# A change to a kernel

A Trainium2 kernel in raw Bass. Each change is traced through the code before it is run; then its result is given, and at the end why.

## The inputs

From the reference program:

~~~python
kernel_name = 'mk_gnn_preln_d4_gnn_r16_60fa2c'
~~~

The reference program's inputs, by name, type and shape:

~~~text
x: float32 [6250, 16]
src: int32 [206250]
dst: int32 [206250]
edge_attr_16: float32 [206250, 16]
edge_attr_8: float32 [206250, 8]
edge_type_90: int32 [206250]
L0_gnn_W1: float32 [16, 32]
L0_gnn_b1: float32 [32]
L0_gnn_W2: float32 [32, 16]
L0_gnn_b2: float32 [16]
L1_gnn_W_msg: float32 [16, 256]
L1_gnn_b_msg: float32 [256]
L1_gnn_W_attn: float32 [16, 256]
L1_gnn_b_attn: float32 [256]
L2_gnn_Ws: float32 [16, 16]
L2_gnn_Wa: float32 [1, 48]
L2_gnn_weight: float32 [30, 16, 16]
L2_gnn_w_comp: float32 [90, 30]
L3_gnn_root_w: float32 [16, 16]
L3_gnn_root_b: float32 [16]
L3_gnn_edge_w: float32 [8, 256]
L3_gnn_edge_b: float32 [256]
~~~

## The kernel

This version passes the check below. Parts that the changes do not touch are left out, as marked.

~~~python
import concourse.bass as bass
from concourse import mybir
from contextlib import ExitStack
N, E, F = 6250, 206250, 16
P = 125
C = E // P
J = N // P
R = 90
NB = 30
D8 = 8
BL = 50
NBL = C // BL
HALF = (NBL - 1) // 2
B1 = 10
NB1 = C // B1
THIRD = NB1 // 3
GROUPS = (3, 3, 3, 1)
SUB = 33
SUBW = C // SUB
MAXES = 2 * B1 - 1
CH = F * F
ROW = 3 * CH
AR = 35200
KX = 6 * F + 3
TW = F + 1
K9 = D8 + 1
PW = F * K9
BIG = 1e38
FAR = 1.0e6
EPS = 1e-5
NARROW = ("conv1", "conv2", "rel", "nn")
WIDTH = {"conv1": F, "conv2": F, "rel": 2 * F, "nn": F}
GROW = {"conv1": F, "conv2": F, "rel": TW, "nn": PW}
PICKED = NARROW
ROOTS = ("deg", "ln1", "ln2", "ln3", "ln4")
PARTS = 3
LANES = 8
NG = (J + LANES - 1) // LANES
Q4 = 4
CHUNKS = {"conv1": (3, 3), "conv2": (4, 3), "rel": (3, 3), "nn": (3, 3)}
NQ = {L: sum(c) for L, c in CHUNKS.items()}
XP = {L: Q4 * n for L, n in NQ.items()}
NP = {L: BL - n for L, n in XP.items()}
TRI = 3
NTRI = XP["nn"] // TRI
NPAIR = XP["rel"] // 2
HC = XP["rel"] // 2
PUTS = {"conv1": 1, "conv2": 1, "rel": 2, "nn": 0}
QW = Q4 * P
def graph_layers(nc, A, out):
    f32, i32, bf16, fp16 = mybir.dt.float32, mybir.dt.int32, mybir.dt.bfloat16, mybir.dt.float16
    ALU, ACT, AX = mybir.AluOpType, mybir.ActivationFunctionType, mybir.AxisListType
    X = AX.X
    ctx = ExitStack()
    with ctx:
        def sb(name, shape, dt=f32):
            return ctx.enter_context(nc.sbuf_tensor(name, shape, dt))
        def dram(name, shape, dt=f32):
            return nc.dram_tensor(name, shape, dt).ap()
        sems = {}
        def S(name):
            if name not in sems:
                sems[name] = ctx.enter_context(nc.semaphore(name))
            return sems[name]
        def pooled(L):
            return NP[L]
        def total(L, key):
            nq = NQ[L]
            codes = 48 if L == "rel" else 32
            return {"g0": 16 * pooled(L) * (HALF + 1), "g1": 16 * pooled(L) * HALF,
                    "r0": 16 * (HALF + 1), "r1": 16 * HALF, "run": NBL, "hg": 16, "hs": 16,
                    "ns": 16 * J, "merged": 1, "tt": 1, "cs": 1, "cb": 1,
                    "code0": codes * (HALF + 1), "code1": codes * HALF, "tb": 1,
                    "oh": 2 * NBL, "acc": nq * NBL, "mk": nq * NBL,
                    "sum": nq * NBL, "put": PUTS[L] * NBL}[key]
        def upto(L, key, value):
            return value + sum(total(M, key) for M in NARROW[:NARROW.index(L)])
# ... lines 78 to 99 left out
        ident = sb("ident", [128, 128])
# ... lines 101 to 114 left out
        TB = sb("TB", [P, PARTS, J * F], bf16)
# ... lines 116 to 124 left out
        arena = sb("arena", [128, AR])
        def ar(a, n):
            return arena[0:P, a:a + n]
        SR = ar(22400, 2 * BL * 2 * F)
        EA = ar(25600, 2 * BL * F)
        def one_hots(L, ats):
            return [ar(at, NG * q * QW // 2).bitcast(bf16).rearrange("p (g c) -> p g c", g=NG)
                    for at, q in zip(ats, CHUNKS[L])]
        def codes(L, ats):
            return [arena[:, at:at + XP[L] * P // 2].bitcast(fp16) for at in ats]
        def masks(at):
            return arena[:, at:at + 3 * QW].rearrange("p (s c) -> p s c", s=3)
        GC = ar(0, 2 * BL * F).rearrange("p (s t w) -> p s t w", s=2, t=BL)
        GR = ar(0, 2 * NP["rel"] * TW).rearrange("p (s t w) -> p s t w", s=2, t=NP["rel"])
        HW = ar(900, BL * TW).rearrange("p (t w) -> p t w", t=BL)
        HS = ar(1760, 2 * XP["rel"] * TW).rearrange("p (s t w) -> p s t w", s=2, t=XP["rel"])
        TR2 = ar(4940, HC * CH)
        OT = [arena[0:R, at:at + HC * P // 2].bitcast(bf16) for at in (8012, 8762)]
        TI = [arena[:, at:at + XP["rel"] * P // 2].bitcast(fp16) for at in (30100, 31600)]
        GN = ar(0, 2 * NP["nn"] * PW).rearrange("p (s t w) -> p s t w", s=2, t=NP["nn"])
        GB = {"conv1": GC, "conv2": GC, "rel": GR, "nn": GN}
# ... lines 146 to 149 left out
        V = ar(2580, BL * TW)
        MR = V[:, 0:BL * F].rearrange("p (t c) -> p t c", t=BL)
        SC2 = V[:, BL * F:BL * TW]
        TM = ar(8988, XP["nn"] * PW)
        MN = ar(12444, BL * F).rearrange("p (t c) -> p t c", t=BL)
        E9 = ar(13244, 2 * BL * K9).rearrange("p (s t k) -> p s t k", s=2, k=K9)
        OH = {"conv1": one_hots("conv1", (7250, 16000)), "conv2": one_hots("conv2", (7250, 16000)),
              "rel": one_hots("rel", (9520, 14770)), "nn": one_hots("nn", (14144, 27200))}
        PI = {"conv1": codes("conv1", (27200, 28950)), "conv2": codes("conv2", (27200, 28950)),
              "rel": codes("rel", (20020, 25600)), "nn": codes("nn", (19394, 20894))}
        LI = {"conv1": codes("conv1", (30700, 32450)), "conv2": codes("conv2", (30700, 32450)),
              "rel": codes("rel", (27100, 28600)), "nn": codes("nn", (24000, 32450))}
        MK = {"conv1": masks(1600), "conv2": masks(1600), "rel": masks(3440), "nn": masks(7488)}
        o = 0
        XS = ar(o, 3 * B1 * ROW).rearrange("p (s a t c) -> p s a t c", s=3, a=3, t=B1); o += 3 * B1 * ROW
        GH = ar(o, 3 * B1 * F).rearrange("p (s t f) -> p s t f", s=3, t=B1); o += 3 * B1 * F
        XT = arena[0:KX, o:o + 3 * B1 * P // 2].bitcast(bf16).rearrange("p (s c) -> p s c", s=3); o += 3 * B1 * P // 2
        W6 = arena[0:KX, o:o + CH].bitcast(bf16); o += CH
        KR = ar(o, 3 * 2 * B1).rearrange("p (s t k) -> p s t k", s=3, k=2); o += 6 * B1
        neg = ar(o, P); o += P
        DC = ar(o, CH); o += CH
        SC = ar(o, 2 * CH).rearrange("p (a c) -> p a c", a=2); o += 2 * CH
        CT = arena[:, o:o + 6 * P].rearrange("p (a c) -> p a c", a=6); o += 6 * P
        YT = arena[:, o:o + 6 * 126].rearrange("p (a c) -> p a c", a=6); o += 6 * 126
        FT = arena[:, o:o + 4 * P].rearrange("p (a c) -> p a c", a=4); o += 4 * P
        CB = ar(o, ROW); o += ROW
        HG = ar(o, ROW); o += ROW
        HM = ar(o, 3 * CH).rearrange("p (a c) -> p a c", a=3); o += 3 * CH
        W1F = arena[0:F + 1, o:o + 2 * CH]; o += 2 * CH
        W1R = arena[0:F + 1, o:o + 2 * CH]; o += 2 * CH
        W1B = arena[0:F + 1, o:o + 3 * CH].bitcast(bf16).rearrange("p (a c) -> p a c", a=3); o += 3 * CH
        assert o <= AR, o
        NODE = ar(0, 2 * 5 * ROW).rearrange("p (s j c) -> p s j c", s=2, j=5)
        o = 0
        dsti = ar(o, C).bitcast(i32); o += C
        prevd = ar(o, C).bitcast(i32); o += C
        typi = ar(o, C).bitcast(i32); o += C
        wide = ar(o, J * P); o += J * P
# ... lines 188 to 196 left out
        CQ = 15
# ... lines 198 to 200 left out
        TR = arena[0:P, 0:4 * R * TW].rearrange("p (s c) -> p s c", s=4)
        TP = arena[0:P, 0:J * (PW + F)].rearrange("p (j c) -> p j c", j=J)
        HT32 = arena[0:2 * F, 0:J * P]
        XN = ar(8000, J * 48).bitcast(bf16).rearrange("p (j k) -> p j k", k=6 * F)
        NT6 = arena[0:6 * F, 10500:10500 + J * P // 2].bitcast(bf16)
        WR6 = arena[0:6 * F, 13700:13700 + R * TW // 2].bitcast(bf16)
        WRB = arena[0:F, 14500:14500 + 3 * R * TW // 2].bitcast(bf16).rearrange("p (a c) -> p a c", a=3)
        NS = ar(20000, J * 2 * F)
        nodeT = arena[0:F, 22000:22000 + J * P]
        PS = ctx.enter_context(nc.psum_tensor("PS", [128, 4096], f32))
# ... lines 211 to 227 left out
        def nodes(t):
            return t.rearrange("(p j) f -> p (j f)", p=P)
        def edges(t):
            return t.rearrange("(p c) -> p c", p=P)
        def edges_w(t):
            return t.rearrange("(p c) f -> p (c f)", p=P)
        def flat(t):
            return t.rearrange("p j f -> p (j f)")
        ea16 = edges_w(A["edge_attr_16"])
        ea8 = edges_w(A["edge_attr_8"])
        def blocks(step, half, fori):
            step(0, 0, 0, True)
            step(1, 1, 0, True)
            with fori(1, half) as k:
                step(2 * k, 0, k, False)
                step(2 * k + 1, 1, k, False)
            step(2 * half, 0, half, False)
        def lagged(step, half, fori):
            step(0, 0, 0, True, None)
            step(1, 1, 0, True, (0, 0, 0, True))
            step(2, 0, 1, False, (1, 1, 0, True))
            with fori(1, half - 1) as k:
                step(2 * k + 1, 1, k, False, (2 * k, 0, k, False))
                step(2 * k + 2, 0, k + 1, False, (2 * k + 1, 1, k, False))
            step(2 * half - 1, 1, half - 1, False, (2 * half - 2, 0, half - 1, False))
            step(2 * half, 0, half, False, (2 * half - 1, 1, half - 1, False))
        def wide_dma(eng, to, of, sem):
            for a, b in ((0, 112), (112, P)):
                eng.dma_start(to[a:b], of[a:b]).then_inc(S(sem), 16)
        def triples(step, fori):
            for s in range(3):
                step(s, s, 0, True)
            with fori(1, THIRD) as k:
                for s in range(3):
                    step(3 * k + s, s, k, False)
        block = ctx.enter_context(nc.Block())
        @block.sync
        def _(sp):
# ... lines 266 to 350 left out
            for n, part in enumerate((0, 1, 2, 0, 1, 0)):
                sp.dma_start(W6[n * F:(n + 1) * F, :], W1B[0:F, part, :]).then_inc(S("l_w6"), 16)
            for part in range(3):
                sp.dma_start(W6[6 * F + part:6 * F + part + 1, :], W1B[F:F + 1, part, :]).then_inc(S("l_w6"), 16)
            sp.wait_ge(S("wrel"), 1)
            sp.dma_start(d_w.rearrange("a r o -> r a o"), small[0:R, 640:896].rearrange("r (a o) -> r a o", a=F))\
# ... lines 357 to 365 left out
            sp.wait_ge(S("x6_1"), 16 * (5 * HALF + 2))
            def features(b, s):
                sp.dma_start(XT[:, s, :], d_x6[:, bass.ds(b * (B1 * P), B1 * P)]).then_inc(S(f"soft_x{s}"), 16)
            def flags(b, s):
                sp.dma_start(KR[:, s], edges_w(d_kr)[:, bass.ds(b * (2 * B1), 2 * B1)].rearrange("p (t k) -> p t k", k=2))\
                    .then_inc(S(f"soft_k{s}"), 16)
            def put(b, s, a, t, n):
                wide_dma(sp, edges_w(d_soft[a])[:, bass.ds(b * (B1 * CH) + t * CH, n * CH)],
                         XS[:, s, a, t:t + n, :].rearrange("p t c -> p (t c)"), f"soft_s{s}")
            def store(b, s, done):
                sp.wait_ge(S("soft_sum"), (B1 - 1) * b + B1 // 2)
                put(b, s, 1, 0, B1 // 2)
                put(b, s, 2, 0, B1 // 2)
                put(b, s, 0, 0, B1)
                sp.wait_ge(S("soft_done"), done)
                put(b, s, 1, B1 // 2, B1 // 2)
                put(b, s, 2, B1 // 2, B1 // 2)
            def soft(b, s, k, first, last=False):
                if not last:
                    if not first or s == 2:
                        sp.wait_ge(S("soft_mm"), 4 * (b - 1))
                    features(b + 1, (s + 1) % 3)
                if not first:
                    sp.wait_ge(S("soft_done"), b - 2)
                flags(b, s)
                if not first or s == 2:
                    store(b - 2, (s + 1) % 3, b - 1)
            features(0, 0)
            for s in range(3):
                soft(s, s, 0, True)
            with sp.Fori(1, THIRD - 1) as k:
                for s in range(3):
                    soft(3 * k + s, s, k, False)
            for s in range(3):
                soft(NB1 - 3 + s, s, THIRD - 1, False, s == 2)
            store(NB1 - 2, 1, NB1 - 1)
            store(NB1 - 1, 2, NB1)
            sp.wait_ge(S("wk_parts"), 3)
            for n, part in enumerate((0, 1, 2, 0, 1, 0)):
                sp.dma_start(WR6[n * F:(n + 1) * F, :], WRB[:, part, :]).then_inc(S("l_w6"), 16)
            for j in range(J):
# ... lines 407 to 421 left out
        def _(gp):
            gp.memset(prevd[0:1, 0:1], -1)
            gp.memset(head_pos[:, :], 0).then_inc(S("pw"), 1)
            gp.iota(qi[:, :], pattern=[[1, J]], base=0, channel_multiplier=J).then_inc(S("iota"), 1)
            gp.memset(ident[:, :], 0.0).then_inc(S("id"), 1)
            gp.wait_ge(S("id"), 1)
            gp.affine_select(out=ident[:, :], in_=ident[:, :], compare_op=ALU.not_equal, fill=1.0,
# ... lines 429 to 431 left out
            def gather(dst, table, index, sem):
                gp.indirect_dma_start(out=dst, out_offset=None, in_=table,
                                      in_offset=bass.IndirectOffsetOnAxis(ap=index, axis=0)).then_inc(S(sem), 16)
            def scatter(table, index, src, sem):
                gp.indirect_dma_start(out=table, out_offset=bass.IndirectOffsetOnAxis(ap=index, axis=0), in_=src,
                                      in_offset=None, bounds_check=table.shape[0] - 1, oob_is_err=False).then_inc(S(sem), 16)
            gp.wait_ge(S("q1"), 1)
            gp.wait_ge(S("d_sub"), 16)
# ... lines 440 to 471 left out
            gp.wait_ge(S("tab_conv2"), 16)
            narrow("conv2")
            gp.wait_ge(S("tab_soft"), 16)
            for b in range(NB1):
                s = b % 3
                if b >= 3:
                    gp.wait_ge(S("soft_prod"), 4 * (b - 2))
                for t in range(B1):
                    gather(GH[:, s, t, :], d_feat, srci[:, b * B1 + t:b * B1 + t + 1], f"soft_g{s}")
            for s in range(3):
                gp.wait_ge(S(f"soft_s{s}"), 160 * THIRD)
            for a in range(3):
                gather(HG[:, a * CH:(a + 1) * CH], d_soft[a], head_pos[:, :], "soft_hg")
# ... lines 485 to 501 left out
        def _(act):
            def store_runs(L):
                w = WIDTH[L]
                run = edges_w(d_run[L])
                return lambda b, s: act.dma_start(run[:, bass.ds(b * (BL * w), BL * w)],
                                                  SR[:, s * BL * w:(s + 1) * BL * w]).then_inc(S(f"n_r{s}"), 16)
            act.wait_ge(S("l_dst"), 32)
            act.dma_start(first_dst[:, :], edges(A["dst"])[:, 0:1], allow_slow_non_contiguous=True).then_inc(S("l_fd"), 16)
            def root(name):
                act.wait_ge(S("root_var"), ROOTS.index(name) + 1)
                act.activation(st2[:, :], st1[:, :], ACT.Sqrt).then_inc(S("root_std"), 1)
# ... lines 513 to 520 left out
            def put(L, b, s):
                act.wait_ge(S("n_sum"), upto(L, "sum", NQ[L] * (b + 1)))
                act.activation(GC[:, s, NP[L]:BL, :], PS[0:P, 3584:3584 + XP[L] * F].rearrange("p (t f) -> p t f", f=F),
                               ACT.Copy).then_inc(S("n_put"), 1)
            def pooled_rows(b, s, k, first):
                act.wait_ge(S(f"n_g{s}"), upto("rel", f"g{s}", 16 * NP["rel"] * (k + 1)))
                if not (first and s == 0):
                    act.wait_ge(S("n_run"), upto("rel", "run", b))
                act.activation(HW[:, 0:NP["rel"], :], GR[:, s], ACT.Copy).then_inc(S("n_gc"), 1)
            def put_half(b, s, first, c):
                act.wait_ge(S("n_sum"), upto("rel", "sum", NQ["rel"] * b + CHUNKS["rel"][0] * (c + 1)))
                if not first:
                    act.wait_ge(S("n_run"), upto("rel", "run", b - 1))
                act.activation(HS[:, s, c * HC:(c + 1) * HC, :],
                               PS[0:P, 3584 + c * HC * TW:3584 + (c + 1) * HC * TW].rearrange("p (t f) -> p t f", f=TW),
                               ACT.Copy).then_inc(S("n_put"), 1)
            def edge_rows(b, s, k, first):
                act.wait_ge(S(f"ea_{s}"), 16 * (HALF + 1 - s) + 16 * (k + 1))
                if not first:
                    act.wait_ge(S("n_run"), upto("nn", "run", b - 1))
                act.activation(E9[:, s, :, 0:D8], EA[:, s * BL * D8:(s + 1) * BL * D8].rearrange("p (t k) -> p t k", k=D8),
                               ACT.Copy).then_inc(S("n_e9"), 1)
            def x6_out(b, s, k, first, g):
                i = 5 * s + g
                act.wait_ge(S("x6_tr"), 5 * b + g + 1)
                if not first or i >= 2:
                    act.wait_ge(S(f"x6_{i % 2}"), 80 * k + 16 * (i // 2))
                bank = PS[0:KX, (i % 2) * 1024:(i % 2) * 1024 + B1 * 64].bitcast(bf16)\
                    .rearrange("p (t c) -> p t c", t=B1)
                act.activation(X6T[:, i % 2, :].rearrange("p (t c) -> p t c", t=B1), bank[:, :, 0:P],
                               ACT.Copy).then_inc(S("x6_ev"), 1)
                act.wait_ge(S("x6_ev"), 5 * b + g + 1)
                act.dma_start(d_x6[:, bass.ds(b * (BL * P) + g * (B1 * P), B1 * P)], X6T[:, i % 2, :])\
                    .then_inc(S(f"x6_{i % 2}"), 16)
            def picked(L):
                store = store_runs(L)
                x6 = L == "conv1"
                def step(b, s, k, first, last):
                    if last and x6:
                        x6_out(*last, 0)
                    if L == "rel" and last:
                        pooled_rows(*last)
                        put_half(last[0], last[1], last[3], 1)
                    if L == "rel":
                        put_half(b, s, first, 0)
                    elif L == "nn":
                        edge_rows(b, s, k, first)
                    elif last:
                        if not last[3]:
                            act.wait_ge(S("n_run"), upto(L, "run", b - 2))
                        put(L, last[0], last[1])
                    if last and x6:
                        for g in (1, 2, 3, 4):
                            x6_out(*last, g)
                    if last:
                        act.wait_ge(S("n_run"), upto(L, "run", last[0] + 1))
                        store(last[0], last[1])
                if L == "nn":
                    act.wait_ge(S("n_tb"), upto(L, "tb", 1))
                lagged(step, HALF, act.Fori)
                if L == "rel":
                    pooled_rows(NBL - 1, 0, HALF, False)
                    put_half(NBL - 1, 0, False, 1)
                elif L != "nn":
                    act.wait_ge(S("n_run"), upto(L, "run", NBL - 2))
                    put(L, NBL - 1, 0)
                if x6:
                    for g in range(5):
                        x6_out(NBL - 1, 0, HALF, False, g)
                act.wait_ge(S("n_run"), upto(L, "run", NBL))
                store(NBL - 1, 0)
# ... lines 592 to 594 left out
            for n in range((J + 3) // 4):
                act.wait_ge(S("t1"), n + 1)
                w = min(4, J - 4 * n) * P
                act.activation(nodeT[:, n * 500:n * 500 + w], PS[0:F, (n % 2) * 512:(n % 2) * 512 + w],
                               ACT.Copy).then_inc(S("t1_ev"), 1)
            act.wait_ge(S("l_w"), 16 * 10)
            for n in range((J + 3) // 4):
                act.wait_ge(S("hid"), n + 1)
                w = min(4, J - 4 * n) * P
                act.activation(HT32[:, n * 500:n * 500 + w], PS[0:2 * F, 1024 + (n % 2) * 512:1024 + (n % 2) * 512 + w],
                               ACT.Relu, bias=b1c[:, 0:1]).then_inc(S("hid_ev"), 1)
            picked("conv2")
            root("ln2")
            def soft(b, s, k, first):
                for n in range(6):
                    act.wait_ge(S("soft_diff"), 6 * b + n + 1)
                    bank = PS[0:P, (6 + n % 2) * 512:(7 + n % 2) * 512]
                    if n < 5:
                        t = B1 - 2 - 2 * n
                        act.activation(XS[:, s, 1, t:t + 2, :], bank.rearrange("p (t c) -> p t c", t=2), ACT.Exp)\
                           .then_inc(S("soft_exp"), 1)
                    else:
                        act.activation(DC, bank[:, 0:CH], ACT.Exp, bias=KR[:, s, 0, 0:1]).then_inc(S("soft_exp"), 1)
            act.wait_ge(S("h_soft"), 1)
            triples(soft, act.Fori)
            act.wait_ge(S("cd"), 2)
            act.activation(FT[:, :, :], FT[:, :, :], ACT.Exp).then_inc(S("ce"), 1)
            act.wait_ge(S("hd"), 1)
            act.activation(HM[:, 0:2, :], HM[:, 0:2, :], ACT.Exp).then_inc(S("he"), 1)
            root("ln3")
            for n in range((J + 7) // 8):
# ... lines 626 to 628 left out
                act.activation(NT6[:, 8 * n * P:(8 * n + w) * P].rearrange("p (j c) -> p j c", c=P), bank[:, 0:w, 0:P],
                               ACT.Copy).then_inc(S("t2_ev"), 1)
            for j in range(J):
                for n in range(2):
# ... lines 633 to 640 left out
            for n in range((J + 3) // 4):
                act.wait_ge(S("t3"), n + 1)
                w = min(4, J - 4 * n) * P
                act.activation(nodeT[:, n * 500:n * 500 + w], PS[0:F, (n % 2) * 512:(n % 2) * 512 + w],
                               ACT.Copy).then_inc(S("t3_ev"), 1)
            for n in range((J + 2) // 3):
                act.wait_ge(S("nn_mm"), n + 1)
# ... lines 648 to 652 left out
            act.wait_ge(S("nn_ev"), (J + 2) // 3)
            act.activation(tmp2[:, :, :], TP[:, :, PW:PW + F], ACT.Copy).then_inc(S("nn_rows"), 1)
            picked("nn")
        @block.tensor
        def _(pe):
# ... lines 658 to 660 left out
            pe.wait_ge(S("bnd"), 1)
            pe.matmul(PS[0:P, 0:P], ones[0:1, 0:P], small[0:1, 400:400 + P], start=True, stop=True).then_inc(S("bnd_b"), 1)
            pe.wait_ge(S("code"), 1)
            for n, t in enumerate((pval, lval, tval)):
# ... lines 665 to 673 left out
            pe.matmul(PS[0:F, 512:515], small[0:F, 0:F], small[0:F, 16:19], start=True, stop=True)
            pe.matmul(PS[0:P, 1024:1024 + F], carryT[0:F, 0:P], small[0:F, 0:F], start=True, stop=True).then_inc(S("gate_v"), 1)
            pe.wait_ge(S("wa"), 2)
            pe.matmul(PS[0:P, 1536:1536 + F], carryT[0:F, 0:P], small[0:F, 0:F], start=True, stop=True)
            pe.matmul(PS[:, 3584:3585], foldt[:, :], small[0:F, 20:21], start=True, stop=True).then_inc(S("gate_v"), 1)
            pe.transpose(PS[0:NB, 2048:2048 + R], small[0:R, 32:32 + NB], ident[0:R, 0:R]).then_inc(S("wct"), 1)
            pe.wait_ge(S("wct_c"), 1)
            pe.matmul(PS[0:R, 2560:2560 + F * F], small[0:NB, 480:480 + R], small[0:NB, 64:64 + F * F],
                      start=True, stop=True).then_inc(S("wrel_p"), 1)
            pe.wait_ge(S("diag"), 1)
            pe.matmul(PS[:, 3072:3072 + P], ones[0:P, :], diag[:, :], start=True, stop=True).then_inc(S("run_p"), 1)
            pe.wait_ge(S("setup"), 1)
            def carries(L, slot):
                w = WIDTH[L]
                pe.wait_ge(S("n_run"), upto(L, "run", NBL))
                tail = SR[:, slot * BL * w:(slot + 1) * BL * w].rearrange("p (t f) -> p t f", f=w)[:, BL - 1, :]
                pe.transpose(PS[0:w, 3072:3072 + P], tail, ident[0:P, 0:P]).then_inc(S("n_tt"), 1)
                pe.wait_ge(S("n_cs"), upto(L, "cs", 1))
                pe.transpose(PS[0:P, 3584:3584 + w], carryT[0:w, 0:P], ident[0:w, 0:w]).then_inc(S("n_cb"), 1)
            def node_transposes(sem, ready):
                pe.wait_ge(S(ready), 1)
                for n in range((J + 3) // 4):
                    if n >= 2:
                        pe.wait_ge(S(sem + "_ev"), n - 1)
                    for j in range(4 * n, min(4 * n + 4, J)):
                        ins = pe.transpose(PS[0:F, (n % 2) * 512 + (j % 4) * P:(n % 2) * 512 + (j % 4 + 1) * P],
                                           h[:, j, :], ident[0:P, 0:P])
                    ins.then_inc(S(sem), 1)
            def split_tr(b, s, k, first, g):
                i = 5 * s + g
                if g == 0:
                    pe.wait_ge(S("split"), b + 1)
                if not first or i >= 2:
                    pe.wait_ge(S("x6_ev"), 5 * b + g - 1)
                bank = PS[0:KX, (i % 2) * 1024:(i % 2) * 1024 + B1 * 64].bitcast(bf16)\
                    .rearrange("p (t c) -> p t c", t=B1)
                for t in range(B1):
                    ins = pe.transpose(bank[:, t, 0:P], X6[:, g * B1 + t, 0:KX], identb[0:P, 0:P])
                ins.then_inc(S("x6_tr"), 1)
# ... lines 713 to 760 left out
            def picked(L):
                pe.wait_ge(S("n_tb"), upto(L, "tb", 1))
                nq = NQ[L]
                def step(b, s, k, first, last):
                    for q in range(nq):
                        pick(L, b, q, not last)
                        if q >= 2:
                            sum_lanes(L, b, q - 2, not last)
                        elif last:
                            sum_lanes(L, last[0], nq - 2 + q, last[0] == 0 if isinstance(last[0], int) else False)
                        if L == "conv1" and last and q < 5:
                            split_tr(*last, q)
                        if L == "rel" and q >= 4:
                            type_weights(b, q - 4, not last)
                        elif L == "rel" and last:
                            type_weights(last[0], q + 2, last[3] and last[1] == 0)
                lagged(step, HALF, pe.Fori)
                for q in (nq - 2, nq - 1):
                    sum_lanes(L, NBL - 1, q, False)
                if L == "rel":
                    for j in (2, 3, 4, 5):
                        type_weights(NBL - 1, j, False)
# ... lines 783 to 788 left out
            for n in range((J + 3) // 4):
# ... lines 790 to 793 left out
                pe.matmul(PS[0:2 * F, 1024 + (n % 2) * 512:1024 + (n % 2) * 512 + w], w1[:, :],
                          nodeT[:, n * 500:n * 500 + w], start=True, stop=True).then_inc(S("hid"), 1)
            pe.wait_ge(S("hid_ev"), (J + 3) // 4)
            for j in range(J):
                at = 2048 + (j // 32) * 512 + (j % 32) * F
                ins = pe.matmul(PS[0:P, at:at + F], HT32[:, j * P:(j + 1) * P], w2[:, :], start=True, stop=True)
            ins.then_inc(S("conv2_in"), 1)
            picked("conv2")
            carries("conv2", 0)
            pe.wait_ge(S("l_w6"), 16 * 9)
            pe.wait_ge(S("neg"), 1)
            def products(b, s, k, which):
                if 0 in which:
                    pe.wait_ge(S(f"soft_x{s}"), 16 * (k + 1))
                for g in which:
                    if not isinstance(b, int) or 4 * b + g >= 2:
                        pe.wait_ge(S("soft_prod"), 4 * b + g - 1)
                    for n in range(GROUPS[g]):
                        bank, t = 3 * (g % 2) + n, 3 * g + n
                        ins = pe.matmul(PS[0:P, bank * 512:(bank + 1) * 512], XT[:, s, t * P:(t + 1) * P],
                                        W6[:, :], start=True, stop=True)
                    ins.then_inc(S("soft_mm"), 1)
            def soft(b, s, k, first, last=False):
                if not last:
                    products(b + 1, (s + 1) % 3, k + (s == 2), (0, 1))
                for n in range(6):
                    if n >= 4 and not last:
                        products(b + 1, (s + 1) % 3, k + (s == 2), (n - 2,))
                    pe.wait_ge(S("soft_max"), MAXES * b + min(B1 + 1 + 2 * n, MAXES))
                    if not first or 6 * s + n >= 2:
                        pe.wait_ge(S("soft_exp"), 6 * b + n - 1)
                    bank = PS[0:P, (6 + n % 2) * 512:(7 + n % 2) * 512]
                    if n < 5:
                        t = B1 - 2 - 2 * n
                        pe.matmul(bank, ident[0:P, 0:P], XS[:, s, 1, t:t + 2, :], start=True, stop=False)
                        pe.matmul(bank, neg, XS[:, s, 0, t:t + 2, :], start=False, stop=True).then_inc(S("soft_diff"), 1)
                    else:
                        pe.matmul(bank[:, 0:CH], ident[0:P, 0:P], XS[:, (s + 2) % 3, 0, B1 - 1, :], start=True, stop=False)
                        pe.matmul(bank[:, 0:CH], neg, XS[:, s, 0, 0, :], start=False, stop=True).then_inc(S("soft_diff"), 1)
            products(0, 0, 0, (0, 1, 2, 3))
            for s in range(3):
                soft(s, s, 0, True)
            with pe.Fori(1, THIRD - 1) as k:
                for s in range(3):
                    soft(3 * k + s, s, k, False)
            for s in range(3):
                soft(NB1 - 3 + s, s, THIRD - 1, False, s == 2)
            pe.wait_ge(S("soft_done"), NB1)
            for a in range(6):
                ins = pe.transpose(PS[:, (a // 4) * 512 + (a % 4) * 128:(a // 4) * 512 + (a % 4) * 128 + P],
                                   XS[:, 2, a // 2, B1 - 1, (a % 2) * 128:(a % 2 + 1) * 128], ident[0:P, 0:P])
            ins.then_inc(S("ct"), 1)
            pe.wait_ge(S("cc"), 4)
# ... lines 847 to 859 left out
            for j in range(J):
                for n in range(3):
# ... lines 862 to 867 left out
                    pe.matmul(PS[0:P, bank:bank + 510], NT6[:, j * P:(j + 1) * P], WR6[:, n * 510:(n + 1) * 510],
                              start=True, stop=True).then_inc(S("rel_mm"), 1)
            pe.wait_ge(S("rel_act"), 2 * J)
            pe.wait_ge(S("rel_evd"), J)
# ... lines 872 to 887 left out
        def _(dve):
            v = nc.vector
            count = [0]
            def link(ins):
                count[0] += 1
                ins.then_inc(S("dve"), 1)
                dve.wait_ge(S("dve"), count[0])
            def bc(ap, n):
                return ap.unsqueeze(2).broadcast_to([ap.shape[0], ap.shape[1], n])
            def mid(ap, n):
                return ap.unsqueeze(1).broadcast_to([ap.shape[0], n, ap.shape[1]])
# ... lines 899 to 1026 left out
                def own_link(i):
                    n[0] += 1
                    i.then_inc(own, 1)
                    dve.wait_ge(own, 8 * b + n[0])
# ... lines 1031 to 1046 left out
                def one_hot(b, s, k, i, lo, hi):
                    if lo == 0 and i == 0:
                        dve.wait_ge(S(f"n_code{s}"), upto(L, f"code{s}", (48 if L == "rel" else 32) * (k + 1)))
                    if lo == 0 and (not isinstance(b, int) or b > 0):
                        dve.wait_ge(S("n_acc"), upto(L, "acc", nq * (b - 1) + sum(CHUNKS[L][:i + 1])))
                    at, n = sum(CHUNKS[L][:i]) * QW, CHUNKS[L][i] * QW
                    for c in range(lo, hi):
                        ins = v.tensor_scalar(OH[L][i][:, c, :], PI[L][s][0:P, at:at + n], lane[0:P, c:c + 1], None, ALU.is_equal)
                    if hi == NG:
                        ins.then_inc(S("n_oh"), 1)
                def mask(b, s, q, start):
                    dve.wait_ge(S("n_acc"), upto(L, "acc", nq * b + q + 1))
                    if q >= 3:
                        dve.wait_ge(S("n_sum"), upto(L, "sum", nq * b + q - 2))
                    elif not start:
                        dve.wait_ge(S("n_sum"), upto(L, "sum", nq * (b - 1) + nq - 2 + (q - nq) % 3))
                    v.scalar_tensor_tensor(MK[L][:, q % 3, :], LI[L][s][:, q * QW:(q + 1) * QW], lane[:, NG:NG + 1],
                                           PS[:, 2048 + (q % 3) * 512:2048 + (q % 3) * 512 + QW],
                                           ALU.is_equal, ALU.mult).then_inc(S("n_mk"), 1)
# ... lines 1066 to 1086 left out
                def product(b, s, u):
                    if u == 0:
                        dve.wait_ge(S("n_e9"), b + 1)
                    dve.wait_ge(S("n_sum"), upto(L, "sum", nq * b + (TRI * u + TRI - 1) // Q4 + 1))
                    at = (u % 4) * 512
                    v.tensor_tensor(TM[:, u * TRI * PW:(u + 1) * TRI * PW].rearrange("p (t o k) -> p t o k", t=TRI, k=K9),
                                    PS[0:P, at:at + TRI * PW].rearrange("p (t o k) -> p t o k", t=TRI, k=K9),
                                    E9[:, s, NP[L] + u * TRI:NP[L] + (u + 1) * TRI, :].unsqueeze(2).broadcast_to([P, TRI, F, K9]),
                                    ALU.mult).then_inc(S("n_pr"), 1)
                def messages(b, s, k):
                    n, own = NP[L], S("n_dve")
                    dve.wait_ge(S("n_pr"), NPAIR * NBL + NTRI * (b + 1))
                    v.tensor_reduce(MN[:, n:BL, :], TM.rearrange("p (t o k) -> p t o k", o=F, k=K9), X, ALU.add)
                    dve.wait_ge(S(f"n_g{s}"), upto(L, f"g{s}", 16 * n * (k + 1)))
                    rows = GN[:, s].rearrange("p t (o k) -> p t o k", k=K9)
                    v.tensor_tensor(rows, rows, E9[:, s, 0:n, :].unsqueeze(2).broadcast_to([P, n, F, K9]),
                                    ALU.mult).then_inc(own, 1)
                    dve.wait_ge(own, 12 * NBL + 2 * b + 1)
                    v.tensor_reduce(MN[:, 0:n, :], rows, X, ALU.add).then_inc(own, 1)
                    dve.wait_ge(own, 12 * NBL + 2 * b + 2)
                def type_hot(b, s, c):
                    if c or not isinstance(b, int) or b > 0:
                        dve.wait_ge(S("n_w"), NPAIR * (b - 1) + NPAIR // 2 * (c + 1)) if not isinstance(b, int) or b > 0 else None
                    v.tensor_scalar(OT[c][:, :], TI[s][0:R, c * HC * P:(c + 1) * HC * P], lane[0:R, 0:1], None, ALU.is_equal)\
                        .then_inc(S("n_ot"), 1)
# ... lines 1112 to 1125 left out
                def fold_inputs(b, c):
                    dve.wait_ge(S("n_pr"), NPAIR * b + NPAIR // 2 * (c + 1))
                    at = NP["rel"] + c * HC
                    v.tensor_reduce(HW[:, at:at + HC, 0:F], TR2.rearrange("p (t o i) -> p t o i", o=F, i=F), X, ALU.add)\
                        .then_inc(S("n_dve"), 1)
                def gate(b, s):
                    n, own = NP["rel"], S("n_dve")
                    dve.wait_ge(S("n_gc"), b + 1)
                    v.tensor_tensor(SC2[:, 0:n], HW[:, 0:n, F], gate_e[:, bass.ds(b * BL, n)], ALU.add)
                    v.tensor_tensor(SC2[:, n:BL], HS[:, s, :, F], gate_e[:, bass.ds(b * BL + n, BL - n)], ALU.add).then_inc(own, 1)
                    dve.wait_ge(own, 8 * NBL + 4 * b + 3)
                    v.tensor_tensor(MR, HW[:, :, 0:F], bc(SC2, F), ALU.mult).then_inc(own, 1)
                    dve.wait_ge(own, 8 * NBL + 4 * b + 4)
# ... lines 1139 to 1261 left out
            for n in range(3):
                v.tensor_copy(W1B[:, n, :], W1F).then_inc(S("w1_parts"), 1)
                dve.wait_ge(S("w1_parts"), n + 1)
                if n < 2:
                    link(v.tensor_tensor(W1F, W1F, W1B[:, n, :], ALU.subtract))
            v.tensor_scalar(neg, ident[0:P, 0:P], -1.0, None, ALU.mult).then_inc(S("neg"), 1)
            link(v.memset(XS[:, 2, 0, B1 - 1, :], -BIG))
            link(v.memset(XS[:, 2, 1:3, B1 - 1, :], 0.0))
            def maxima(b, s):
                for n in range(MAXES):
                    if n == 0:
                        dve.wait_ge(S("soft_prod"), 4 * b + 4)
                    else:
                        dve.wait_ge(S("soft_max"), MAXES * b + n)
                    if n < B1:
                        prev = XS[:, s, 0, n - 1, :] if n else XS[:, (s + 2) % 3, 0, B1 - 1, :]
                        v.scalar_tensor_tensor(XS[:, s, 0, n, :], prev, KR[:, s, n, 0:1], XS[:, s, 1, n, :],
                                               ALU.add, ALU.max).then_inc(S("soft_max"), 1)
                    else:
                        t = MAXES - 1 - n
                        v.scalar_tensor_tensor(XS[:, s, 0, t, :], XS[:, s, 0, t + 1, :], KR[:, s, t + 1, 0:1],
                                               XS[:, s, 0, t, :], ALU.add, ALU.max).then_inc(S("soft_max"), 1)
                    yield
            def sums(b, s):
                def weigh(t):
                    dve.wait_ge(S("soft_exp"), 6 * b + (B1 - t) // 2)
                    v.tensor_tensor(XS[:, s, 2, t:t + 2, :], XS[:, s, 2, t:t + 2, :],
                                    XS[:, s, 1, t:t + 2, :], ALU.mult).then_inc(S("soft_num"), 1)
                weigh(B1 - 2)
                yield
                weigh(0)
                yield
                dve.wait_ge(S("soft_exp"), 6 * b + 6)
                dve.wait_ge(S("soft_done"), b) if not isinstance(b, int) or b > 0 else None
                v.tensor_tensor(SC, XS[:, (s + 2) % 3, 1:3, B1 - 1, :], mid(DC, 2),
                                ALU.mult).then_inc(S("soft_carry"), 1)
                yield
                for t in range(B1):
                    to = XS[:, s, 1:3, t, :]
                    if t == 0:
                        dve.wait_ge(S("soft_num"), 5 * b + 2)
                        dve.wait_ge(S("soft_carry"), b + 1)
                        ins = v.tensor_tensor(to, to, SC, ALU.add)
                    else:
                        if t % 2 == 0:
                            dve.wait_ge(S("soft_num"), 5 * b + min(t // 2 + 2, 5))
                        dve.wait_ge(S("soft_sum"), (B1 - 1) * b + t)
                        ins = v.scalar_tensor_tensor(to, XS[:, s, 1:3, t - 1, :], KR[:, s, t, 1:2], to, ALU.mult, ALU.add)
                    ins.then_inc(S("soft_sum") if t < B1 - 1 else S("soft_done"), 1)
                    yield
                    if t % 2 and t < B1 - 3:
                        weigh(t + 1)
                        yield
            def soft(b, s, k, first):
                dve.wait_ge(S(f"soft_g{s}"), 16 * B1 * (k + 1))
                dve.wait_ge(S(f"soft_k{s}"), 16 * (k + 1))
                if not first:
                    dve.wait_ge(S(f"soft_s{s}"), 160 * k)
                t = 0
                for g, n in enumerate(GROUPS):
                    dve.wait_ge(S("soft_mm"), 4 * b + g + 1)
                    at = 3 * (g % 2) * 512
                    for a in range(2):
                        ins = v.tensor_tensor(XS[:, s, 1 + a, t:t + n, :].rearrange("p t (i o) -> p t i o", i=F),
                                              PS[0:P, at:at + n * 512].rearrange("p (t a i o) -> p t a i o", a=2, i=F, o=F)[:, :, a],
                                              GH[:, s, t:t + n, :].unsqueeze(3).broadcast_to([P, n, F, F]), ALU.mult)
                    ins.then_inc(S("soft_prod"), 1)
                    t += n
                other = iter(()) if first and s == 0 else sums(b - 1, (s + 2) % 3)
                for _ in maxima(b, s):
                    next(other, None)
                for _ in other:
                    pass
# ... lines 1335 to 1412 left out
_OUTS = [((N, F), 'float32')]
def kernel(**inputs):
# ... lines 1415 to 1420 left out
    for name in sorted(inputs):
        a = _np.ascontiguousarray(inputs[name])
        arrays[f"in_{name}"] = a
        args[name] = nc.dram_tensor(f"in_{name}", a.shape, _mybir.dt.from_np(a.dtype), kind="ExternalInput").ap()
    out = nc.dram_tensor("out_0", _OUTS[0][0], _mybir.dt.float32, kind="ExternalOutput").ap()
# ... lines 1426 to 1429 left out
~~~

## The check

Each version is built for the chip and then run in the instruction-level simulator with its race detector on. The run must end, and the outputs must be finite and agree with the reference within bounds. A version can fail by a data race, a semaphore race, a deadlock, NaN or inf, wrong values, a read of memory that it has not written, or a refusal by the build. The simulator fills memory that was never written with NaN and refuses most reads of bytes that still belong to an earlier tile. The race detector takes semaphore waits and drains, with what follows from them, as order. Queue order serves between TensorE's matmuls and transposes, except in the row-tile case below; on another engine it does not order a compute instruction's write after an earlier compute instruction's read, whatever the distance. It also counts as data races, when nothing orders them, two engines on one PSUM bank and 32-partition quadrant, reads included; two matmuls from different row tiles of one tiling mode into one bank and quadrant; and two Pool instructions in which different Q7 cores both read or both write the same 16 partitions, the cores being counted from each operand's start partition. A wait on an engine's compute instruction covers its earlier compute instructions. Most reads of SBUF or PSUM bytes last written under another tensor's name are refused, padding included.

## Change 1, to the kernel above

~~~diff
--- before.py
+++ after.py
@@ -14,7 +14,10 @@
 B1 = 10
 NB1 = C // B1
 THIRD = NB1 // 3
-GROUPS = (3, 3, 3, 1)
+GROUPS = (2, 2, 2)
+NG3 = len(GROUPS)
+AT = sum(GROUPS)
+NA = B1 - AT
 SUB = 33
 SUBW = C // SUB
 MAXES = 2 * B1 - 1
@@ -169,6 +172,8 @@
         neg = ar(o, P); o += P
         DC = ar(o, CH); o += CH
         SC = ar(o, 2 * CH).rearrange("p (a c) -> p a c", a=2); o += 2 * CH
+        PB_END = o + 3 * NA * 2 * CH
+        PB = ar(o, 3 * NA * 2 * CH).rearrange("p (s t a c) -> p s t a c", s=3, t=NA, a=2)
         CT = arena[:, o:o + 6 * P].rearrange("p (a c) -> p a c", a=6); o += 6 * P
         YT = arena[:, o:o + 6 * 126].rearrange("p (a c) -> p a c", a=6); o += 6 * 126
         FT = arena[:, o:o + 4 * P].rearrange("p (a c) -> p a c", a=4); o += 4 * P
@@ -178,7 +183,8 @@
         W1F = arena[0:F + 1, o:o + 2 * CH]; o += 2 * CH
         W1R = arena[0:F + 1, o:o + 2 * CH]; o += 2 * CH
         W1B = arena[0:F + 1, o:o + 3 * CH].bitcast(bf16).rearrange("p (a c) -> p a c", a=3); o += 3 * CH
-        assert o <= AR, o
+        o = max(o, 32768)
+        assert PB_END <= o <= AR, o
         NODE = ar(0, 2 * 5 * ROW).rearrange("p (s j c) -> p s j c", s=2, j=5)
         o = 0
         dsti = ar(o, C).bitcast(i32); o += C
@@ -382,22 +388,23 @@
                 put(b, s, 2, B1 // 2, B1 // 2)
             def soft(b, s, k, first, last=False):
                 if not last:
-                    if not first or s == 2:
-                        sp.wait_ge(S("soft_mm"), 4 * (b - 1))
-                    features(b + 1, (s + 1) % 3)
+                    if not first or s >= 1:
+                        sp.wait_ge(S("soft_mm"), NG3 * b)
+                    features(b + 2, (s + 2) % 3)
                 if not first:
                     sp.wait_ge(S("soft_done"), b - 2)
                 flags(b, s)
                 if not first or s == 2:
                     store(b - 2, (s + 1) % 3, b - 1)
             features(0, 0)
+            features(1, 1)
             for s in range(3):
                 soft(s, s, 0, True)
             with sp.Fori(1, THIRD - 1) as k:
                 for s in range(3):
                     soft(3 * k + s, s, k, False)
             for s in range(3):
-                soft(NB1 - 3 + s, s, THIRD - 1, False, s == 2)
+                soft(NB1 - 3 + s, s, THIRD - 1, False, s >= 1)
             store(NB1 - 2, 1, NB1 - 1)
             store(NB1 - 1, 2, NB1)
             sp.wait_ge(S("wk_parts"), 3)
@@ -475,7 +482,8 @@
             for b in range(NB1):
                 s = b % 3
                 if b >= 3:
-                    gp.wait_ge(S("soft_prod"), 4 * (b - 2))
+                    gp.wait_ge(S("soft_prod"), NG3 * (b - 2))
+                    gp.wait_ge(S("soft_ap"), NA * (b - 2))
                 for t in range(B1):
                     gather(GH[:, s, t, :], d_feat, srci[:, b * B1 + t:b * B1 + t + 1], f"soft_g{s}")
             for s in range(3):
@@ -605,8 +613,25 @@
                                ACT.Relu, bias=b1c[:, 0:1]).then_inc(S("hid_ev"), 1)
             picked("conv2")
             root("ln2")
-            def soft(b, s, k, first):
+            def scaled(b, s, k, t):
+                n = t - AT
+                act.wait_ge(S("soft_am"), NA * b + n + 1)
+                if n == 0:
+                    act.wait_ge(S(f"soft_g{s}"), 16 * B1 * (k + 1))
+                    if not isinstance(b, int) or b >= 3:
+                        act.wait_ge(S("soft_num"), 5 * (b - 2))
+                bank = PS[0:P, (4 + n % 2) * 512:(5 + n % 2) * 512].rearrange("p (a i o) -> p i a o", a=2, i=F)
+                for i in range(F):
+                    ins = act.activation(PB[:, s, n].rearrange("p a (i o) -> p i a o", i=F)[:, i], bank[:, i], ACT.Copy,
+                                         scale=GH[:, s, t, i:i + 1])
+                ins.then_inc(S("soft_ap"), 1)
+            def soft(b, s, k, first, left):
+                if left >= 1:
+                    for t in range(AT + 1, B1):
+                        scaled(b + 1, (s + 1) % 3, k + (s == 2), t)
                 for n in range(6):
+                    if n == 4 and left >= 2:
+                        scaled(b + 2, (s + 2) % 3, k + (s >= 1), AT)
                     act.wait_ge(S("soft_diff"), 6 * b + n + 1)
                     bank = PS[0:P, (6 + n % 2) * 512:(7 + n % 2) * 512]
                     if n < 5:
@@ -616,7 +641,16 @@
                     else:
                         act.activation(DC, bank[:, 0:CH], ACT.Exp, bias=KR[:, s, 0, 0:1]).then_inc(S("soft_exp"), 1)
             act.wait_ge(S("h_soft"), 1)
-            triples(soft, act.Fori)
+            for t in range(AT, B1):
+                scaled(0, 0, 0, t)
+            scaled(1, 1, 0, AT)
+            for s in range(3):
+                soft(s, s, 0, True, 2)
+            with act.Fori(1, THIRD - 1) as k:
+                for s in range(3):
+                    soft(3 * k + s, s, k, False, 2)
+            for s in range(3):
+                soft(NB1 - 3 + s, s, THIRD - 1, False, 2 - s)
             act.wait_ge(S("cd"), 2)
             act.activation(FT[:, :, :], FT[:, :, :], ACT.Exp).then_inc(S("ce"), 1)
             act.wait_ge(S("hd"), 1)
@@ -802,42 +836,65 @@
             carries("conv2", 0)
             pe.wait_ge(S("l_w6"), 16 * 9)
             pe.wait_ge(S("neg"), 1)
-            def products(b, s, k, which):
-                if 0 in which:
+            def products(b, s, k, g):
+                if g == 0:
                     pe.wait_ge(S(f"soft_x{s}"), 16 * (k + 1))
-                for g in which:
-                    if not isinstance(b, int) or 4 * b + g >= 2:
-                        pe.wait_ge(S("soft_prod"), 4 * b + g - 1)
-                    for n in range(GROUPS[g]):
-                        bank, t = 3 * (g % 2) + n, 3 * g + n
-                        ins = pe.matmul(PS[0:P, bank * 512:(bank + 1) * 512], XT[:, s, t * P:(t + 1) * P],
-                                        W6[:, :], start=True, stop=True)
-                    ins.then_inc(S("soft_mm"), 1)
-            def soft(b, s, k, first, last=False):
-                if not last:
-                    products(b + 1, (s + 1) % 3, k + (s == 2), (0, 1))
+                    if not isinstance(b, int) or b > 0:
+                        pe.wait_ge(S("soft_prod"), NG3 * b)
+                if g == 2:
+                    pe.wait_ge(S("soft_prod"), NG3 * b + 1)
+                for n in range(GROUPS[g]):
+                    bank, t = 2 * (g % 2) + n, 2 * g + n
+                    ins = pe.matmul(PS[0:P, bank * 512:(bank + 1) * 512], XT[:, s, t * P:(t + 1) * P],
+                                    W6[:, :], start=True, stop=True)
+                ins.then_inc(S("soft_mm"), 1)
+            def scalable(b, s, k, t):
+                n = t - AT
+                if n == 0:
+                    pe.wait_ge(S(f"soft_x{s}"), 16 * (k + 1))
+                if not isinstance(b, int) or NA * b + n >= 2:
+                    pe.wait_ge(S("soft_ap"), NA * b + n - 1)
+                pe.matmul(PS[0:P, (4 + n % 2) * 512:(5 + n % 2) * 512], XT[:, s, t * P:(t + 1) * P],
+                          W6[:, :], start=True, stop=True).then_inc(S("soft_am"), 1)
+            def soft(b, s, k, first, left):
+                ahead, k1 = (s + 1) % 3, k + (s == 2)
+                if left >= 1:
+                    products(b + 1, ahead, k1, 0)
+                    products(b + 1, ahead, k1, 1)
+                    for t in range(AT + 2, B1):
+                        scalable(b + 1, ahead, k1, t)
                 for n in range(6):
-                    if n >= 4 and not last:
-                        products(b + 1, (s + 1) % 3, k + (s == 2), (n - 2,))
+                    if n == 4 and left >= 2:
+                        scalable(b + 2, (s + 2) % 3, k + (s >= 1), AT)
+                    if n == 5 and left >= 1:
+                        products(b + 1, ahead, k1, 2)
                     pe.wait_ge(S("soft_max"), MAXES * b + min(B1 + 1 + 2 * n, MAXES))
                     if not first or 6 * s + n >= 2:
                         pe.wait_ge(S("soft_exp"), 6 * b + n - 1)
                     bank = PS[0:P, (6 + n % 2) * 512:(7 + n % 2) * 512]
                     if n < 5:
                         t = B1 - 2 - 2 * n
-                        pe.matmul(bank, ident[0:P, 0:P], XS[:, s, 1, t:t + 2, :], start=True, stop=False)
+                        logits = XS[:, s, 1, t:t + 2, :] if t < AT else PB[:, s, t - AT:t - AT + 2, 0, :]
+                        pe.matmul(bank, ident[0:P, 0:P], logits, start=True, stop=False)
                         pe.matmul(bank, neg, XS[:, s, 0, t:t + 2, :], start=False, stop=True).then_inc(S("soft_diff"), 1)
                     else:
                         pe.matmul(bank[:, 0:CH], ident[0:P, 0:P], XS[:, (s + 2) % 3, 0, B1 - 1, :], start=True, stop=False)
                         pe.matmul(bank[:, 0:CH], neg, XS[:, s, 0, 0, :], start=False, stop=True).then_inc(S("soft_diff"), 1)
-            products(0, 0, 0, (0, 1, 2, 3))
+                if left >= 2:
+                    scalable(b + 2, (s + 2) % 3, k + (s >= 1), AT + 1)
+            for g in range(NG3):
+                products(0, 0, 0, g)
+            for t in range(AT, B1):
+                scalable(0, 0, 0, t)
+            for t in (AT, AT + 1):
+                scalable(1, 1, 0, t)
             for s in range(3):
-                soft(s, s, 0, True)
+                soft(s, s, 0, True, 2)
             with pe.Fori(1, THIRD - 1) as k:
                 for s in range(3):
-                    soft(3 * k + s, s, k, False)
+                    soft(3 * k + s, s, k, False, 2)
             for s in range(3):
-                soft(NB1 - 3 + s, s, THIRD - 1, False, s == 2)
+                soft(NB1 - 3 + s, s, THIRD - 1, False, 2 - s)
             pe.wait_ge(S("soft_done"), NB1)
             for a in range(6):
                 ins = pe.transpose(PS[:, (a // 4) * 512 + (a % 4) * 128:(a // 4) * 512 + (a % 4) * 128 + P],
@@ -1270,12 +1327,15 @@
             def maxima(b, s):
                 for n in range(MAXES):
                     if n == 0:
-                        dve.wait_ge(S("soft_prod"), 4 * b + 4)
+                        dve.wait_ge(S("soft_prod"), NG3 * b + NG3)
                     else:
                         dve.wait_ge(S("soft_max"), MAXES * b + n)
+                    if AT <= n < B1:
+                        dve.wait_ge(S("soft_ap"), NA * b + n - AT + 1)
                     if n < B1:
+                        logits = XS[:, s, 1, n, :] if n < AT else PB[:, s, n - AT, 0, :]
                         prev = XS[:, s, 0, n - 1, :] if n else XS[:, (s + 2) % 3, 0, B1 - 1, :]
-                        v.scalar_tensor_tensor(XS[:, s, 0, n, :], prev, KR[:, s, n, 0:1], XS[:, s, 1, n, :],
+                        v.scalar_tensor_tensor(XS[:, s, 0, n, :], prev, KR[:, s, n, 0:1], logits,
                                                ALU.add, ALU.max).then_inc(S("soft_max"), 1)
                     else:
                         t = MAXES - 1 - n
@@ -1285,7 +1345,8 @@
             def sums(b, s):
                 def weigh(t):
                     dve.wait_ge(S("soft_exp"), 6 * b + (B1 - t) // 2)
-                    v.tensor_tensor(XS[:, s, 2, t:t + 2, :], XS[:, s, 2, t:t + 2, :],
+                    rows = XS[:, s, 2, t:t + 2, :] if t < AT else PB[:, s, t - AT:t - AT + 2, 1, :]
+                    v.tensor_tensor(XS[:, s, 2, t:t + 2, :], rows,
                                     XS[:, s, 1, t:t + 2, :], ALU.mult).then_inc(S("soft_num"), 1)
                 weigh(B1 - 2)
                 yield
@@ -1319,8 +1380,8 @@
                     dve.wait_ge(S(f"soft_s{s}"), 160 * k)
                 t = 0
                 for g, n in enumerate(GROUPS):
-                    dve.wait_ge(S("soft_mm"), 4 * b + g + 1)
-                    at = 3 * (g % 2) * 512
+                    dve.wait_ge(S("soft_mm"), NG3 * b + g + 1)
+                    at = 2 * (g % 2) * 512
                     for a in range(2):
                         ins = v.tensor_tensor(XS[:, s, 1 + a, t:t + n, :].rearrange("p t (i o) -> p t i o", i=F),
                                               PS[0:P, at:at + n * 512].rearrange("p (t a i o) -> p t a i o", a=2, i=F, o=F)[:, :, a],
~~~

### Trace

1. The hunks, in order:
   - Constants: `GROUPS = (2, 2, 2)` gives NG3 = 3, AT = 6, NA = 4. C = 1650, NB1 = 165, THIRD = 55.
   - Arena: a new view `PB`, laid over CT and what follows it, with `o = max(o, 32768)`.
   - Sync: `features` runs two blocks ahead, gated by `soft_mm` >= NG3*b. Slots XT[0..2] and semaphores soft_x{s} are concerned.
   - Pool: gathers also wait on `soft_ap`.
   - ScalarE: `scaled` reads PSUM bank 4 or 5 and writes PB with GH as scale, counted by soft_ap.
   - TensorE: `products` uses banks 0-3. `scalable` uses banks 4 and 5 and increments soft_am. Rows t >= 6 of the logits come from PB.
   - VectorE: `maxima` and `weigh` read PB for t >= 6, and the group waits use NG3.

2. Space. XS ends at 23040, GH 23520, XT 25395, W6 25651, KR 25711, neg 25836, DC 26092, SC 26604. PB takes 3*4*512 = 6144 words, so PB_END = 32748. The old chain adds 750+756+500+768+768+768+512+512+768 = 6102 and reaches 32706, so `o` becomes 32768. `assert PB_END <= o <= AR` holds with 35200.

3. Is PB written while W1B is still being copied into W6? PB overlays W1F, W1R and W1B. TensorE waits `l_w6` >= 144 before any `scalable`, and ScalarE's `scaled` waits `soft_am`, so the copies have landed. At the far end, HG is gathered after `soft_s{s}` reaches 160*THIRD, which follows all soft_done. Who writes CB, YT and the like earlier is partly left out (scans and similar lines); no printed line initialises them before the loop.

4. Operands of `scaled`. Input `bank[:, i]` is [P, 2, 16] in PSUM, output is [P, 2, 16] with step 256 in PB, and the scale is `GH[:, s, t, i:i+1]`, a [P,1] fp32 operand. The Trainium skill's ScalarE page gives scale as an immediate or a per-partition pointer, with PSUM and SBUF operands both allowed. The (a i o) order matches VectorE's rearrange, so the values are the same products.

5. soft_am and soft_ap counts. TensorE issues block 0 t = 6..9, block 1 t = 6, 7; soft(0) issues block 1 t = 8, 9, then block 2 t = 6, 7. Order is by m = 4*b + n throughout. Bank 4 + m%2 needs m-2 evacuated, and `wait_ge(S("soft_ap"), NA * b + n - 1)` says that. ScalarE's order is block 0 t = 6..9, block 1 t = 6, then soft(0): block 1 t = 7, 8, 9 and block 2 t = 6. At the end, soft(162) has left 2, soft(163) left 1, soft(164) left 0, so block 164 is the last. The counts close.

6. PB reuse. Block b writes slot b%3, last read by block b-3. `soft_num` >= 5*(b-2) means all five weighs of block b-3 are done, and each weigh follows the exp of the difference matmul that read PB. Covered. GH reuse in the Pool queue waits both `soft_prod` and `soft_ap` for block b-3, which covers both readers.

7. Could the queues lock up? TensorE in soft(b) at n == 5 wants `soft_prod` >= 3*(b+1)+1, that is VectorE's first group of block b+1. VectorE reaches it after maxima(b), which needs soft_ap of block b, and sums(b-1), which needs soft_exp of block b-1; both come from work already issued in soft(b-1). Group 2 of block b+1 is asked for only after that. No cycle appears. The sync queue issues features(b+2) in its soft(b), before TensorE's n == 4 needs it.

8. XT reuse. `features(b + 2, (s + 2) % 3)` overwrites the slot of block b-1. The gate is `soft_mm` >= NG3*b, met when group 2 of block b-1 is done. But soft_mm counts only `products`; are the `scalable` reads of block b-1 earlier on TensorE?
   - Middle trip, b = 30: group 2 of block 29 is issued in soft(28) at n == 5. scalable(29, 6) and (29, 7) came in soft(27), and (29, 8), (29, 9) at the head of soft(28). All precede the increment, and the skill's TensorE page says matmuls complete in program order. Covered.
   - b = 2: wait for 6. Group 2 of block 1 is issued in soft(0) at n == 5, after block 1 t = 6, 7 (prologue) and t = 8, 9 (head of soft(0)). Covered.
   - b = 1: wait for 3, then features(3, 0) into XT[:, 0]. The prologue runs differently: `for g in range(NG3): products(0, 0, 0, g)` comes first, and only then `for t in range(AT, B1): scalable(0, 0, 0, t)`. soft_mm is already 3 when group 2 of block 0 completes, while four matmuls reading XT[:, 0, 750:1250] are still to come.

9. Does anything else hold back that DMA? In sync, soft(0) skips its soft_mm wait (`first`, s = 0), issues features(2, 2), skips soft_done, and issues flags(0, 0). soft(1) waits soft_mm >= 3 and issues features(3, 0) at once; the soft_done wait sits after it and is skipped for first. No soft_am or soft_ap wait exists on that queue. Meanwhile scalable(0, ., 8) waits `soft_ap` >= 1 and t = 9 waits >= 2, each behind sixteen ScalarE activations per row. So the DMA write of XT[:, 0, 0:1250] and the stationary reads at t = 6..9 are unordered. The last two reads are held until well after soft_mm reaches 3, so block 3's features could replace block 0's columns in time as well.

10. Other prologue effects. scalable(0, 0, 0, 6) waits soft_x0 >= 16 again, a value products(0) already saw, so that wait adds no order against the new write. Slots 1 and 2 have no such gap, from step 8.

11. Weighing. The layout, counts, banks and PB reuse hold. The one fault is the start-up overwrite of XT slot 0 by features(3, 0), gated only on soft_mm = 3 while block 0's scalable matmuls follow that count. It is unordered on every schedule, so a data race on SBUF is expected to be reported first; altered values in block 0 would be its consequence.

Verdict before the run: it fails with a data race (chance of passing: 4 in 100).

### Result

The version failed with a data race.

~~~text
RaceCondition: Single-core race (core 0)
WRITE(arena) without proper synchronization with prior op READ(arena) which is PE instruction #12552, but this WRITE is only synchronized with PE instructions through #12551. The current op is SDMA packets on HWDGE queue of SP (qSPDynamicHW) engines 0,1,2,3,4,5,6,7,8,9,10 (#235 on engine 0).
Prior Instruction I-22552 :  PE Matmult wait:S[soft_x0]>=16 out=[dt.float32@PS_set+2048:[[4096, 125], [1, 512]]] in=[dt.bfloat16@arena_set+50790:[[70400, 99], [1, 512]], dt.bfloat16@arena_set+47790:[[70400, 99], [1, 125]]] start_tensor_calc=True stop_tensor_calc=True tile_size=(128, 128) tile_position=(0, 0)  update:S[soft_am]++1
Current Instruction I-247 :  SP DMACopy wait:S[soft_mm]>=3 out=[dt.bfloat16@arena_set+47040:[[70400, 99], [1, 1250]]] in=[dt.bfloat16@d_x6_set+3750:[[206250, 99], [1, 1250]]] queue=qSPDynamicHW mode=Copy oob_is_err=True cce_op=AluOpType.bypass single_packet=False ant_dge_precooked=True  update:S[soft_x0]+=16
  Fil
~~~

## Trying a fix

Step 8 found it, at b = 1: the write at 47040 is features(3, 0) with `soft_mm`>=3, and the unordered read #12552, updating `soft_am`, is a block 0 `scalable` at t = 6 (47790 is 47040 + 6 * 125). Block 0's last counted group must follow its scalables, as in later blocks.

~~~diff
--- before.py
+++ after.py
@@ -883,8 +883,9 @@
                 if left >= 2:
                     scalable(b + 2, (s + 2) % 3, k + (s >= 1), AT + 1)
-            for g in range(NG3):
+            for g in range(NG3 - 1):
                 products(0, 0, 0, g)
             for t in range(AT, B1):
                 scalable(0, 0, 0, t)
+            products(0, 0, 0, NG3 - 1)
             for t in (AT, AT + 1):
                 scalable(1, 1, 0, t)
~~~

With group 2 issued last, `soft_mm` reaches 3 only after every TensorE read of XT slot 0 for block 0, so the DMA is ordered without a new wait. All counts stay. The new risk is a start-up deadlock: rows 8 and 9 wait for `soft_ap`, but ScalarE's first rows need only `soft_am`, `h_soft` and the gathers, none of which needs group 2. A second fault could lie in left-out lines that touch PB's words. Chance of passing: 80 in 100.

The patched version passed the check.

The run confirms the cause and, on the simulator, that start-up does not lock up; the version was not run on a chip. The patch cures the fault with no new wait. Block 0's group 2 now stands behind rows 8 and 9, which wait for ScalarE. The lines that raise `h_soft` and `tab_soft`, for which ScalarE and the gathers wait, are left out, so the claim that none of these needs group 2 rested on them until the run. "must follow its scalables" is too strong: a wait on `soft_am` in Sync before `features(3, 0)` would also order the write.

## Why change 1 failed

The deciding rule is on the Trainium skill's TensorE page: matmuls start and complete in program order, so a count covers only reads issued up to its increment. Before the change every printed read of XT was in `products`, which raised `soft_mm` itself, so the refill's wait covered them all. A chip would be exposed too: the DMA may replace columns that rows 8 and 9 have yet to read; wrong block 0 values are likely (not run).

The trace in hindsight. The forecast was right, and by the true cause. Step 8's b = 1 case decided it, and step 9 excluded any other wait on the Sync queue. The b = 2 and b = 30 trips of step 8 hold when recounted.

Step 3 left open, because of omitted lines, who else uses the bytes under PB; step 7 argued freedom from deadlock by hand. The patched version differs only in the prologue order, so its run settles both for the simulator, though not for a chip.

To carry over. When a change adds readers of a rotating buffer that signal a different semaphore from the one gating its refill, check in the prologue as well as in the loop that the counted instruction is issued after every new reader of that slot on the same engine, or that the refill is ordered after those readers in another way, such as a wait on their own semaphore.
